# Modulated gated delta-rule attention followed by a top-2 expert feed-forward layer

A Trainium2 kernel in raw Bass, and a series of changes to it. Each change is traced through the code, then its result is given.

The kernel works in three parts. `modulation_and_gates` normalises each of the 8 samples and stores `h`, `rows` and `gates` in DRAM scratch; `attention` runs 16 heads per sample and sums their outputs in `y_acc`; `experts` adds the result, chooses two of six experts and stores the output. Each part gives the sync, scalar, vector, tensor and, in `attention`, Pool queues their own loops, and the queues meet only through semaphores. Several semaphores are raised once at the start, so that a full count is the number of completions plus one, and the helper `wait` skips constant values up to 1. In `attention`, `Step.at` turns a step number and a count per step into the value to wait for, and the vector queue prepares one head while it finishes the one before.

## The inputs

The reference program's inputs, by name, type and shape:

~~~text
L0_attn_hidden_states: float32 [8, 512, 256]
L0_attn_W_qkvz: float32 [12288, 256]
L0_attn_W_ba: float32 [64, 256]
L0_attn_conv_w: float32 [8192, 1, 4]
L0_attn_dt_bias: float32 [32]
L0_attn_A_log: float32 [32]
L0_attn_norm_weight: float32 [128]
L0_attn_W_out: float32 [256, 4096]
L0_ffn_gate_W: float32 [6, 256]
L0_ffn_W1: float32 [6, 256, 176]
L0_ffn_b1: float32 [6, 176]
L0_ffn_W2: float32 [6, 176, 256]
L0_ffn_b2: float32 [6, 256]
L0_c: float32 [8, 256]
L0_wmod: float32 [256, 1536]
~~~

## The kernel

This version passes the check below. Parts that the changes do not touch are left out, as marked.

~~~python
from contextlib import ExitStack
import numpy as np
import concourse.bass as bass
from concourse import mybir
FP = mybir.dt.float32
BF = mybir.dt.bfloat16
U32 = mybir.dt.uint32
ALU = mybir.AluOpType
ACT = mybir.ActivationFunctionType
AX = mybir.AxisListType
P = 128
B, S, D = 8, 512, 256
KT = D // P
KH, VH, DH = 16, 32, 128
CH = 64
NC = S // CH
NIT = B * KH
E, F = 6, 176
FH = F // 2
TAPS = 4
MODS = 6 * KT
SHIFT_A, SCALE_A, GATE_A, SHIFT_B, SCALE_B, GATE_B = range(0, MODS, KT)
BIG = 1e30
LEVELS = 6
Q_G, Q_BETA, Q_EG, Q_W, Q_GL0, Q_GL1 = range(6)
NQ = 6
C_NCEG, C_EG, C_W, C_GL0, C_GL1, C_S2, C_QS = range(7)
PAD = TAPS - 1
def const_columns():
    return [("ident", P), ("mean", P), ("ones", P), ("tri", P), ("blk", P), ("sel0", P), ("sel1", P),
            ("eye", CH), ("bound_t", CH), ("bound_n", CH), ("mask", LEVELS * CH)]
def const_at(name):
    at = 0
    for n, w in const_columns():
        if n == name:
            return at, w
        at += w
    raise KeyError(name)
CONSTS = sum(w for _, w in const_columns())
def constants():
# ... lines 41 to 51 left out
    }
    return np.concatenate([np.asarray(parts[n], np.float32) for n, _ in const_columns()], axis=1)
def over(ap, shape):
    return ap.unsqueeze(2).to_broadcast(shape)
def each(ap, n):
    return ap.unsqueeze(1).to_broadcast([ap.shape[0], n, ap.shape[1]])
def wait(eng, sem, value):
    if not (isinstance(value, int) and value <= 1):
        eng.wait_ge(sem, value)
def modulation_and_gates(nc, io, scratch, const):
    with ExitStack() as ctx:
        def sb(name, shape, dt=FP):
            return ctx.enter_context(nc.sbuf_tensor(name, shape, dt))
        def pb(name):
            return ctx.enter_context(nc.psum_tensor(name, [P, 512], FP))
        def sem(name):
            return ctx.enter_context(nc.semaphore(name))
# ... lines 69 to 92 left out
        p_mod, p_mean, p_var, p_ba, p_g, p_t = (pb(f"p_{n}") for n in ("mod", "mean", "var", "ba", "g", "t"))
        consts_in, x_in, h_out, gates_out = sem("consts_in"), sem("x_in"), sem("h_out"), sem("gates_out")
        silu_done, mod_mm, mod_done, rate_done = sem("silu_done"), sem("mod_mm"), sem("mod_done"), sem("rate_done")
        mean_mm, centred, squared, var_mm = sem("mean_mm"), sem("centred"), sem("squared"), sem("var_mm")
        var_eps, std_done, h_done, ba_mm = sem("var_eps"), sem("std_done"), sem("h_done"), sem("ba_mm")
        exp_b, a_dt, abs_a, exp_a, ea1 = sem("exp_b"), sem("a_dt"), sem("abs_a"), sem("exp_a"), sem("ea1")
        log_a, graw_done, cum_mm, gcum_done = sem("log_a"), sem("graw_done"), sem("cum_mm"), sem("gcum_done")
        passed = sem("passed1")
        exp_g, row_mm, row_done, beta_done = sem("exp_g"), sem("row_mm"), sem("row_done"), sem("beta_done")
        block = ctx.enter_context(nc.Block())
        @block.sync
        def _(sp):
            for counted in (centred, gates_out, h_out):
                sp.sem_inc(counted, 1)
            sp.dma_start(const["all"], io["consts"]).then_inc(consts_in, 16)
            sp.dma_start(const["norm_w"], io["norm_w"]).then_inc(consts_in, 16)
            sp.dma_start(cond[:], io["cond"]).then_inc(consts_in, 16)
            sp.dma_start(wmod[:], io["wmod"]).then_inc(consts_in, 16)
            sp.dma_start(w_ba[:], io["w_ba"]).then_inc(consts_in, 16)
            sp.dma_start(dt_b[:], io["dt_b"]).then_inc(consts_in, 16)
            sp.dma_start(a_log[:], io["a_log"]).then_inc(consts_in, 16)
            with sp.Fori(0, B) as b:
                sp.wait_ge(centred, b + 1)
                sp.sem_inc(passed, 1)
                sp.dma_start(x[:], io["x"][b]).then_inc(x_in, 16)
                sp.wait_ge(h_done, (b + 1) * 2)
                sp.sem_inc(passed, 1)
                sp.dma_start(scratch["h"][b], h[:]).then_inc(h_out, 16)
                sp.wait_ge(row_done, b + 1)
                sp.sem_inc(passed, 1)
                sp.dma_start(scratch["rows"][b].rearrange("h k (c i) -> (k c) h i", i=CH),
                             grow[:].rearrange("p (h i) -> p h i", h=2)).then_inc(gates_out, 16)
                sp.wait_ge(exp_g, (b + 1) * 3)
                sp.sem_inc(passed, 1)
                sp.wait_ge(beta_done, (b + 1) * 3)
                sp.sem_inc(passed, 1)
                sp.dma_start(scratch["gates"][b].rearrange("k p n -> p k n"),
                             gates[:].rearrange("p k q c -> p k (q c)")).then_inc(gates_out, 16)
                sp.wait_ge(h_out, (b + 1) * 16 + 1)
                sp.sem_inc(passed, 1)
                sp.wait_ge(gates_out, (b + 1) * 32 + 1)
                sp.sem_inc(passed, 1)
        @block.scalar
        def _(act):
            act.wait_ge(consts_in, 7 * 16)
            act.activation(silu_c[:], cond[:], ACT.Silu).then_inc(silu_done, 1)
            act.activation(rate[:], a_log[:], ACT.Exp).then_inc(rate_done, 1)
            with act.Fori(0, B) as b:
                act.wait_ge(centred, b + 2)
                act.activation(xsq[:], xc[:], ACT.Square).then_inc(squared, 1)
                act.wait_ge(var_eps, b + 1)
                act.activation(std[:], std[:], ACT.Sqrt).then_inc(std_done, 1)
                act.wait_ge(ba_mm, b + 1)
                raw_b = p_ba[:, 0:2 * KH * NC].rearrange("p (c g k) -> p g k c", c=NC, g=2)[:, 0]
                act.activation(eb[:], raw_b, ACT.Exp, scale=-1.0).then_inc(exp_b, 1)
                act.wait_ge(a_dt, b + 1)
                act.activation(ab[:], aa[:], ACT.Abs).then_inc(abs_a, 1)
                act.wait_ge(abs_a, b + 1)
                act.activation(ea[:], ab[:], ACT.Exp, scale=-1.0).then_inc(exp_a, 1)
                act.wait_ge(ea1, b + 1)
                act.activation(ea[:], ea[:], ACT.Ln).then_inc(log_a, 1)
                act.wait_ge(gcum_done, (b + 1) * 2)
                wait(act, gates_out, b * 32 + 1)
                act.activation(gates[:, :, Q_EG, :], gcum[:].rearrange("p (k c) -> p k c", c=NC), ACT.Exp)\
                   .then_inc(exp_g, 1)
                act.activation(gates[:, :, Q_W, :], gtail[:].rearrange("p (k c) -> p k c", c=NC), ACT.Exp)\
                   .then_inc(exp_g, 1)
                act.activation(gates[:, :, Q_GL0:Q_GL1 + 1, :],
                               p_g[:, 2 * P:4 * P].rearrange("p (q k c) -> p k q c", q=2, c=NC), ACT.Exp)\
                   .then_inc(exp_g, 1)
                act.wait_ge(row_mm, b + 1)
                act.activation(grow[:], p_t[:, 0:P], ACT.Copy).then_inc(row_done, 1)
        @block.vector
        def _(dve):
# ... lines 167 to 194 left out
            with dve.Fori(0, B) as b:
                dve.wait_ge(mean_mm, b + 1)
                dve.tensor_tensor(xc[:], x[:], each(p_mean[:], KT), ALU.subtract).then_inc(centred, 1)
                dve.tensor_copy(modb[:], mod_v[:, b, :]).then_inc(h_done, 1)
                dve.wait_ge(var_mm, b + 1)
                dve.tensor_scalar(std[:], p_var[:], 1e-5, None, ALU.add).then_inc(var_eps, 1)
                dve.wait_ge(std_done, b + 1)
                dve.reciprocal(std[:], std[:]).then_inc(beta_done, 1)
                dve.wait_ge(beta_done, b * 3 + 1)
                dve.tensor_tensor(xc[:], xc[:], each(std[:], KT), ALU.mult).then_inc(beta_done, 1)
                dve.wait_ge(beta_done, b * 3 + 2)
                wait(dve, h_out, b * 16 + 1)
                for kt in range(KT):
                    last = dve.tensor_scalar(h[:, kt, :], xc[:, kt, :], modb[:, SCALE_A + kt:SCALE_A + kt + 1],
                                             modb[:, SHIFT_A + kt:SHIFT_A + kt + 1], ALU.mult, ALU.add)
                last.then_inc(h_done, 1)
                dve.wait_ge(exp_b, b + 1)
                raw_a = p_ba[:, 0:2 * KH * NC].rearrange("p (c g k) -> p g k c", c=NC, g=2)[:, 1]
# ... lines 213 to 216 left out
                dve.tensor_scalar(eb[:], eb[:], 1.0, None, ALU.add).then_inc(graw_done, 1)
                dve.wait_ge(log_a, b + 1)
                dve.scalar_tensor_tensor(aa[:], aa[:], 0.0, ea[:], ALU.max, ALU.add).then_inc(graw_done, 1)
                dve.wait_ge(graw_done, b * 3 + 2)
                dve.scalar_tensor_tensor(graw[:].rearrange("p (k c) -> p k c", c=NC), aa[:], -1.0,
                                         over(rate[:], [P, KH, NC]), ALU.mult, ALU.mult).then_inc(graw_done, 1)
                wait(dve, gates_out, b * 32 + 1)
                dve.reciprocal(gates[:, :, Q_BETA, :], eb[:])
                dve.wait_ge(cum_mm, b + 1)
                dve.tensor_copy(gcum[:], p_g[:, 0:P]).then_inc(gcum_done, 1)
                dve.wait_ge(gcum_done, b * 2 + 1)
                dve.tensor_tensor(gtail[:], p_g[:, P:2 * P], gcum[:], ALU.subtract).then_inc(gcum_done, 1)
                dve.tensor_copy(gates[:, :, Q_G, :], gcum[:].rearrange("p (k c) -> p k c", c=NC))\
                   .then_inc(beta_done, 1)
        @block.tensor
        def _(pe):
            pe.wait_ge(consts_in, 7 * 16)
            pe.wait_ge(silu_done, 1)
            for m in range(MODS):
                for kt in range(KT):
                    last = pe.matmul(p_mod[:, m * B:(m + 1) * B], wmod[:, kt, m * P:(m + 1) * P], silu_c[:, kt, :],
                                     start=(kt == 0), stop=(kt == KT - 1))
            last.then_inc(mod_mm, 1)
            with pe.Fori(0, B) as b:
                pe.wait_ge(x_in, (b + 1) * 16)
                for kt in range(KT):
                    last = pe.matmul(p_mean[:], const["mean"], x[:, kt, :], start=(kt == 0), stop=(kt == KT - 1))
                last.then_inc(mean_mm, 1)
                pe.wait_ge(squared, b + 1)
                for kt in range(KT):
                    last = pe.matmul(p_var[:], const["mean"], xsq[:, kt, :], start=(kt == 0), stop=(kt == KT - 1))
                last.then_inc(var_mm, 1)
                pe.wait_ge(h_done, (b + 1) * 2)
                for c in range(NC):
                    for hh in range(2):
                        for kt in range(KT):
                            last = pe.matmul(p_ba[hh * CH:(hh + 1) * CH, c * 2 * KH:(c + 1) * 2 * KH],
                                             h[:, kt, c * CH:(c + 1) * CH],
                                             w_ba[:, kt, hh * 2 * KH:(hh + 1) * 2 * KH],
                                             start=(kt == 0), stop=(kt == KT - 1))
                last.then_inc(ba_mm, 1)
                pe.wait_ge(graw_done, (b + 1) * 3)
                for n, m in enumerate(("tri", "blk", "sel0", "sel1")):
                    last = pe.matmul(p_g[:, n * P:(n + 1) * P], const[m], graw[:], start=True, stop=True)
                last.then_inc(cum_mm, 1)
                pe.wait_ge(gcum_done, b * 2 + 1)
                pe.transpose(p_t[:, 0:P], gcum[:], const["ident"]).then_inc(row_mm, 1)
def attention(nc, io, scratch, const):
    PK, PQ, PV0, PV1, PZ0, PZ1 = range(6)
    with ExitStack() as ctx:
        def sb(name, shape, dt=FP):
            return ctx.enter_context(nc.sbuf_tensor(name, shape, dt))
        def two(name, shape, dt=FP):
            return [sb(f"{name}{n}", shape, dt) for n in range(2)]
        def pb(name, banks):
            return ctx.enter_context(nc.psum_tensor(name, [P, 512 * banks], FP))
        def sem(name):
            return ctx.enter_context(nc.semaphore(name))
# ... lines 275 to 293 left out
        dec_t, dec_n, a_dec = (sb(n, [P, NC, CH]) for n in ("dec_t", "dec_n", "a_dec"))
        attn = two("attn", [P, NC, P])
        a_full, a_half = sb("a_full", [P, NC, P]), sb("a_half", [P, NC, P], BF)
        k_tok, v_tok = two("k_tok", [P, NC, P]), two("v_tok", [P, NC, P])
        eye_h, ident_h = sb("eye_h", [P, CH], BF), sb("ident_h", [P, P], BF)
        q_h, y_h, e_h = (sb(n, [P, NC, CH], BF) for n in ("q_h", "y_h", "e_h"))
        y_bd, x_bd = sb("y_bd", [P, NC, P], BF), sb("x_bd", [P, NC, P], BF)
        y0, y1, imy = (sb(n, [P, NC, CH]) for n in ("y0", "y1", "imy"))
        inv_t = two("inv_t", [P, NC, P])
        state = two("state", [P, 2 * DH])
        rr, qs_s, vx = (sb(n, [P, DH]) for n in ("rr", "qs_s", "vx"))
# ... lines 305 to 313 left out
        p_x = p_prep[:, 512:1024].bitcast(BF)
        counts = dict(proj=6, pre_done=4, z_done=2, tap=12, kqv=4, sq=1, ss_mm=1, ss_done=1, gsm=11,
                      dec_in=3, dec=2, kk_mm=1, a_dec_done=1, attn_done=1, a_bd=2, a_hf=1, kt_mm=1, k_tok_done=1,
                      vt_mm=1, v_tok_done=1, q_mm=6, x_mm=6, y_mm=5, q_done=6, y_done=6, ybd=6, xbd=6,
                      e_mm=2, n_mm=2, imy_done=2, e_done=2, y1_done=1, inv_done=1,
                      s_mm=7, r_done=7, qs_done=7, t_mm=8, vw0=7, vw1=7, vx_done=8, u_mm=7, o_mm=8,
                      s_done=7, o_done=8, osq=8, osm=4, o_nrm_done=1, ot_mm=1, h_done=1, y_out=1, y_added=1)
        s = {n: sem(f"at_{n}") for n in counts}
        fed = [sem("fed0"), sem("fed1")]
        w_fed = [sem("w_fed0"), sem("w_fed1")]
        init, y_zero, y_store = sem("init"), sem("y_zero"), sem("y_store")
        passed = sem("passed")
        FED = 6 * 16
        block = ctx.enter_context(nc.Block())
        class Step:
            def __init__(self, number, parity, round_):
                self.number, self.p, self.round = number, parity, round_
            def at(self, name, k, back=0):
                return (self.number - back) * counts[name] + k + 1
            def wait(self, eng, name, k=None, back=0):
                wait(eng, s[name], self.at(name, counts[name] if k is None else k, back))
        def mat(t):
            return t[:].rearrange("p c f -> p (c f)")
        SCHEDULE = ("G P0 b0 P1 c0 T0 P2 a1 U0 b1 P3 c1 SQ KK a2 T1 b2 KT c2 U1 L0 a3 VT M1 b3 Y1 c3 P4 M2 a4 b4 Y2 "
                    "c4 M3 a5 Y3 b5 c5 P5 M4 a6 Y4 b6 c6 M5 a7 Y5 b7 c7 E1 N1 E2 ON N2 OY").split()
        def run(emit, eng, j, i):
            for name in SCHEDULE:
                if name[0].islower():
                    if i is not None:
                        emit(name[0], i, int(name[1]))
                elif name in ("ON", "OY"):
                    if i is not None:
                        emit(name, i, 0)
                elif name[1:].isdigit():
                    emit(name[0], j, int(name[1]))
                else:
                    emit(name, j, 0)
        def loop(eng, emit, after_sample=None):
            run(emit, eng, Step(0, 0, 0), None)
            with eng.Fori(0, B) as b:
                with eng.Fori(0, KH // 2) as k2:
                    m = b * (KH // 2) + k2
                    run(emit, eng, Step(m * 2 + 1, 1, m), Step(m * 2, 0, m))
                    run(emit, eng, Step(m * 2 + 2, 0, m + 1), Step(m * 2 + 1, 1, m))
                if after_sample:
                    after_sample(b)
        @block.sync
        def _(sp):
            def feed(j, b, kh, parity):
                for name in ("proj", "pre_done", "tap", "gsm", "dec_in"):
                    wait(sp, s[name], (j - 1) * counts[name] + 1)
                    sp.sem_inc(passed, 1)
                sp.dma_start(w_in[parity][:], io["w_in"][kh]).then_inc(fed[parity], 16)
                sp.dma_start(hid[parity][:], scratch["h"][b]).then_inc(fed[parity], 16)
                sp.dma_start(taps[parity][:], io["taps"][kh]).then_inc(fed[parity], 16)
                sp.dma_start(g_col[parity][:].rearrange("p q c -> p (q c)"), scratch["gates"][b, kh])\
                  .then_inc(fed[parity], 16)
                for hh in range(2):
                    row = scratch["rows"][b, hh, kh, :]
                    sp.dma_start(g_row[parity][hh * CH:(hh + 1) * CH, :, :].rearrange("p c f -> p (c f)"),
                                 row.partition_broadcast(CH)).then_inc(fed[parity], 16)
                wait(sp, s["y_out"], j - 1 + 1)
                sp.sem_inc(passed, 1)
                sp.dma_start(w_out[parity][:], io["w_out"][kh]).then_inc(w_fed[parity], 16)
            feed(0, 0, 0, 0)
            feed(1, 0, 1, 1)
            with sp.Fori(1, KH // 2) as k2:
                feed(k2 * 2, 0, k2 * 2, 0)
                feed(k2 * 2 + 1, 0, k2 * 2 + 1, 1)
            with sp.Fori(1, B) as b:
                with sp.Fori(0, KH // 2) as k2:
                    feed(b * KH + k2 * 2, b, k2 * 2, 0)
                    feed(b * KH + k2 * 2 + 1, b, k2 * 2 + 1, 1)
            feed(NIT, 0, 0, 0)
            sp.wait_ge(w_fed[0], 16 * (NIT // 2 + 1))
            sp.wait_ge(fed[0], FED * (NIT // 2 + 1))
        @block.tensor
        def _(pe):
            pe.wait_ge(init, 1)
            def emit(name, t, n):
# ... lines 394 to 425 left out
                elif name == "VT":
                    t.wait(pe, "kqv", 4)
                    t.wait(pe, "y_added", back=2)
                    for c in range(NC):
                        last = pe.transpose(p_out[:, c * P:(c + 1) * P], v_t[:, c].rearrange("p h i -> p (h i)"),
# ... lines 431 to 458 left out
                elif name == "E":
# ... lines 460 to 464 left out
                    for c in range(NC):
                        last = pe.matmul(p_prep[:, c * CH:(c + 1) * CH], a_full[:, c, :], y[:, c, :],
                                         start=True, stop=True)
                    last.then_inc(s["e_mm"], 1)
# ... lines 469 to 474 left out
                elif name == "N":
# ... lines 476 to 480 left out
                    last.then_inc(s["n_mm"], 1)
                elif name == "a" and n > 0:
                    t.wait(pe, "s_done", n)
                    t.wait(pe, "r_done", n - 1)
# ... lines 485 to 518 left out
                elif name == "OY":
                    t.wait(pe, "h_done")
                    pe.wait_ge(w_fed[p], (t.round + 1) * 16)
                    for o in range(KT):
                        for hh in range(2):
                            last = pe.matmul(p_out[:, o * S:(o + 1) * S], w_out[p][:, hh, o * P:(o + 1) * P],
                                             h_t[:, hh, :], start=(hh == 0), stop=(hh == 1))
                    last.then_inc(s["y_out"], 1)
            loop(pe, emit)
        @block.scalar
# ... lines 529 to 603 left out
        def _(dve):
            dve.wait_ge(init, 1)
            eye = const["eye"]
            def emit(name, t, n):
                p = t.p
                if name == "T":
                    for k in range(PAD):
                        for u in range(2):
                            tile = 2 * n + u
                            if k == 0:
                                t.wait(dve, "pre_done", tile + 1)
                            else:
                                t.wait(dve, "tap", 6 * n + 2 * (k - 1) + u + 1)
# ... lines 617 to 627 left out
                elif name == "KK":
                    kk = p_prep[:].rearrange("p (c f) -> p c f", f=P)
                    t.wait(dve, "kk_mm")
                    t.wait(dve, "dec", 2)
                    t.wait(dve, "a_bd", back=1)
                    dve.tensor_tensor(a_dec[:], kk[:, :, 0:CH], dec_n[:], ALU.mult).then_inc(s["a_dec_done"], 1)
                    t.wait(dve, "o_mm", back=2)
# ... lines 635 to 638 left out
                elif name == "KT":
                    t.wait(dve, "a_bd")
                    t.wait(dve, "q_mm", back=1)
                    for hh in range(2):
                        half = slice(hh * CH, (hh + 1) * CH)
                        last = dve.tensor_copy(a_half[half, :, half], a_full[half, :, half])
                    last.then_inc(s["a_hf"], 1)
                elif name in ("L", "M"):
# ... lines 647 to 665 left out
                elif name == "E":
                    t.wait(dve, "e_mm", n)
                    t.wait(dve, "imy_done", n)
                    dve.tensor_tensor(e_h[:], p_prep[:, 0:512].rearrange("p (c f) -> p c f", f=CH), imy[:],
                                      ALU.add).then_inc(s["e_done"], 1)
                elif name == "N" and n == 1:
                    t.wait(dve, "n_mm", 1)
                    dve.tensor_tensor(y1[:], p_prep[:, 0:512].rearrange("p (c f) -> p c f", f=CH), y0[:],
                                      ALU.add).then_inc(s["y1_done"], 1)
                elif name == "N":
                    t.wait(dve, "n_mm", 2)
                    t.wait(dve, "t_mm", back=2)
                    for hh in range(2):
                        half = slice(hh * CH, (hh + 1) * CH)
                        last = dve.tensor_tensor(inv_t[p][half, :, half],
                                                 p_prep[half, 0:512].rearrange("p (c f) -> p c f", f=CH),
                                                 y1[half], ALU.add)
                    last.then_inc(s["inv_done"], 1)
                elif name == "a" and n > 0:
                    t.wait(dve, "s_mm", n)
                    t.wait(dve, "t_mm", n)
# ... lines 687 to 694 left out
                    last.then_inc(s["r_done"], 1)
                elif name == "b" and n < NC - 1:
                    t.wait(dve, "t_mm", n + 1)
                    t.wait(dve, "u_mm", n)
# ... lines 699 to 723 left out
                elif name == "ON":
                    t.wait(dve, "ot_mm")
                    t.wait(dve, "z_done")
                    t.wait(dve, "y_out", back=1)
                    for hh in range(2):
                        last = dve.scalar_tensor_tensor(
# ... lines 730 to 733 left out
                elif name == "OY":
                    t.wait(dve, "y_out")
                    t.wait(dve, "y_added", back=1)
                    dve.wait_ge(y_zero, t.sample + 1)
                    dve.tensor_tensor(y_acc[:], p_out[:], y_acc[:], ALU.add).then_inc(s["y_added"], 1)
            def spread(t, n, y):
                t.wait(dve, "y_done", n)
                for hh in range(2):
                    half = slice(hh * CH, (hh + 1) * CH)
                    last = dve.tensor_copy(y_bd[half, :, half], y[half])
                last.then_inc(s["ybd"], 1)
# ... lines 745 to 748 left out
                    for u in range(2):
                        cur = Step(m * 2 + u, u, m)
                        cur.sample = b
                        run(emit, dve, Step(m * 2 + 1 + u, 1 - u, m + u), cur)
        @block.gpsimd
        def _(pool):
            for counted in s.values():
                pool.sem_inc(counted, 1)
            for tile in (a_full, attn[0], attn[1], inv_t[0], inv_t[1]):
                pool.memset(tile[:], 0.0)
            for tile in (a_half, y_bd):
                pool.memset(tile[:], 0.0)
            pool.memset(vw[:], 0.0)
            pool.memset(pre[:], 0.0)
            pool.memset(y_acc[:], 0.0).then_inc(y_zero, 1)
            for n, v in enumerate((0.5, -2.0, -1.0)):
                pool.memset(exps[:, n, :], v)
            pool.memset(neg_half[:], -0.5)
# ... lines 767 to 769 left out
            def emit(name, t, n):
# ... lines 771 to 781 left out
                elif name == "SQ":
# ... lines 783 to 787 left out
                    g = g_col[p]
                    t.wait(pool, "y_added", back=2)
                    pool.sem_inc(passed, 1)
                    pool.tensor_copy(out[:, C_EG:C_GL1 + 1, :], g[:, Q_EG:Q_GL1 + 1, :]).then_inc(s["gsm"], 1)
                    t.wait(pool, "ss_done")
                    n16 = norms[:].rearrange("p a c -> p (a c)")
                    pool.tensor_tensor(n16, n16, exps[:, 0, :], ALU.pow).then_inc(s["gsm"], 1)
                    t.wait(pool, "gsm", 2)
                    pool.sem_inc(passed, 1)
                    pool.tensor_scalar(n16, n16, 1e-6, None, ALU.add).then_inc(s["gsm"], 1)
                    t.wait(pool, "gsm", 3)
# ... lines 799 to 803 left out
                    t.wait(pool, "gsm", 5)
                    pool.sem_inc(passed, 1)
                    pool.tensor_scalar(negc[:], cc[:], -1.0, None, ALU.mult).then_inc(s["gsm"], 1)
                    pool.tensor_tensor(cnk[:], cc[:], norms[:, 0, :], ALU.mult).then_inc(s["gsm"], 1)
# ... lines 808 to 812 left out
                    t.wait(pool, "gsm", 10)
                    pool.sem_inc(passed, 1)
                    pool.tensor_scalar(out[:, C_QS, :], inv_q[:], float(DH) ** -0.5, None, ALU.mult)\
                        .then_inc(s["gsm"], 1)
                elif name == "KK":
# ... lines 818 to 820 left out
                    for hh in range(2):
                        half = slice(hh * CH, (hh + 1) * CH)
                        if hh:
                            t.wait(pool, "a_bd", 1)
                        pool.tensor_tensor(a_full[half, :, half], a_dec[half],
                                           over(negc[half], [CH, NC, CH]), ALU.mult).then_inc(s["a_bd"], 1)
                elif name == "Y" and n == LEVELS - 1 or name == "N" and n == 1:
                    y, k = (y0, 1) if name == "Y" else (y1, 2)
                    if k == 1:
                        t.wait(pool, "a_bd")
                        t.wait(pool, "y_done", LEVELS)
                        t.wait(pool, "e_done", back=1)
                    else:
                        t.wait(pool, "y1_done")
                        t.wait(pool, "e_done", 1)
                    pool.tensor_tensor(imy[:], each(const["eye"], NC), y[:], ALU.subtract)\
                        .then_inc(s["imy_done"], 1)
                elif name == "ON":
                    t.wait(pool, "osq")
                    pool.tensor_tensor(o_sc[:], o_ss[:], cols[p][:, C_S2, :], ALU.mult).then_inc(s["osm"], 1)
                    t.wait(pool, "osm", 1)
                    pool.sem_inc(passed, 1)
                    pool.tensor_scalar(o_sc[:], o_sc[:], 1e-6, None, ALU.add).then_inc(s["osm"], 1)
                    t.wait(pool, "osm", 2)
                    pool.tensor_tensor(o_sc[:], o_sc[:], neg_half[:], ALU.pow).then_inc(s["osm"], 1)
                    t.wait(pool, "osm", 3)
                    pool.tensor_tensor(o_sc[:], o_sc[:], cols[p][:, C_QS, :], ALU.mult).then_inc(s["osm"], 1)
                    t.wait(pool, "osm", 4)
                    t.wait(pool, "ot_mm", back=1)
                    pool.tensor_tensor(o_nrm[:], o_tok[:], over(o_sc[:], [P, NC, DH]), ALU.mult)\
                        .then_inc(s["o_nrm_done"], 1)
            def after_sample(b):
                pool.wait_ge(s["y_added"], (b + 1) * KH + 1)
                pool.dma_start(scratch["y"][b], y_acc[:]).then_inc(y_store, 16)
                pool.wait_ge(y_store, (b + 1) * 16)
                pool.sem_inc(passed, 1)
                pool.memset(y_acc[:], 0.0).then_inc(y_zero, 1)
            loop(pool, emit, after_sample)
def experts(nc, io, scratch, const):
    with ExitStack() as ctx:
        def sb(name, shape, dt=FP):
            return ctx.enter_context(nc.sbuf_tensor(name, shape, dt))
        def pb(name):
            return ctx.enter_context(nc.psum_tensor(name, [P, 512], FP))
        def sem(name):
            return ctx.enter_context(nc.semaphore(name))
# ... lines 867 to 883 left out
        p_o = [pb("p_o0"), pb("p_o1")]
        gate_in, x_in, w_got, out_sent = sem("gate_in"), sem("ex_x_in"), sem("w_got"), sem("out_sent")
        summed, mean_mm, centred, squared = sem("summed"), sem("mean2_mm"), sem("centred2"), sem("squared2")
        var_mm, var_eps, std_done, normed = sem("var2_mm"), sem("var2_eps"), sem("std2_done"), sem("normed")
        h_done, pooled, gate_mm, chosen = sem("h2_done"), sem("pooled"), sem("gate_mm"), sem("chosen")
        gstep, exp_done, share_mm, share_done = sem("gstep"), sem("exp_done"), sem("share_mm"), sem("share_done")
        up_mm, gelu_done, w2_done, down_mm = sem("up_mm"), sem("gelu_done"), sem("w2_done"), sem("down_mm")
        biased, out_done, mod_got = sem("biased"), sem("out_done"), sem("mod_got")
        passed = sem("passed2")
        NG = 9
        block = ctx.enter_context(nc.Block())
        @block.sync
        def _(sp):
            for counted in (out_done, out_sent):
                sp.sem_inc(counted, 1)
            sp.dma_start(w_gate[:], io["w_gate"]).then_inc(gate_in, 16)
            with sp.Fori(0, B) as b:
                sp.wait_ge(out_done, b * 2 + 1)
                sp.sem_inc(passed, 1)
                sp.dma_start(x[:], io["x"][b]).then_inc(x_in, 16)
                sp.dma_start(y[:].rearrange("p k t -> p (k t)"), scratch["y"][b]).then_inc(x_in, 16)
                sp.wait_ge(chosen, b + 1)
                sp.sem_inc(passed, 1)
                for k in range(2):
                    e = sp.value_load(top_at[0:1, k:k + 1], min_val=0, max_val=E - 1)
                    sp.dma_start(w1[k][:], io["w1"][e]).then_inc(w_got, 16)
                    sp.dma_start(w2[k][:], io["w2"][e]).then_inc(w_got, 16)
                    sp.dma_start(b1[k][:], io["b1"][e]).then_inc(w_got, 16)
                    sp.dma_start(b2[k][:], io["b2"][e]).then_inc(w_got, 16)
                sp.wait_ge(out_done, (b + 1) * 2 + 1)
                sp.sem_inc(passed, 1)
                sp.dma_start(io["out"][b], out_t[:]).then_inc(out_sent, 16)
            sp.wait_ge(out_sent, B * 16 + 1)
        @block.scalar
        def _(act):
            with act.Fori(0, B) as b:
                act.wait_ge(centred, b + 1)
                act.activation(xsq[:], xc[:], ACT.Square).then_inc(squared, 1)
                act.wait_ge(var_eps, b + 1)
                act.activation(std[:], std[:], ACT.Sqrt).then_inc(std_done, 1)
                act.wait_ge(gstep, b * NG + 3)
                act.activation(prob[:], logit[:], ACT.Exp, bias=stat[:, 1:2], accum_out=stat[:, 2:3])\
                   .then_inc(exp_done, 1)
                act.wait_ge(w_got, (b + 1) * 128)
                for n in range(4):
                    act.wait_ge(up_mm, b * 4 + n + 1)
                    act.activation(act_t[:, n, :], p_h[n % 2][0:FH, :], ACT.Gelu, bias=b1[n // 2][:, n % 2:n % 2 + 1])\
                       .then_inc(gelu_done, 1)
        @block.vector
        def _(dve):
            dve.memset(logit[:], -BIG)
            with dve.Fori(0, B) as b:
# ... lines 936 to 942 left out
                dve.wait_ge(mean_mm, b + 1)
                dve.tensor_tensor(xc[:], x[:], each(p_mean[:], KT), ALU.subtract).then_inc(centred, 1)
                dve.wait_ge(var_mm, b + 1)
                dve.tensor_scalar(std[:], p_var[:], 1e-5, None, ALU.add).then_inc(var_eps, 1)
# ... lines 947 to 967 left out
                dve.wait_ge(gstep, b * NG + 5)
                dve.sem_inc(passed, 1)
                dve.max(top[:], prob[:]).then_inc(gstep, 1)
                dve.wait_ge(gstep, b * NG + 6)
                dve.sem_inc(passed, 1)
                dve.max_index(top_at[:], top[:], prob[:]).then_inc(chosen, 1)
                dve.reduce_sum(stat[:, 0:1], top[:, 0:2], AX.X).then_inc(gstep, 1)
# ... lines 975 to 984 left out
                last.then_inc(w2_done, 1)
                dve.tensor_scalar(b2w[:], b2[0][:], share_all[:, 0:1], None, ALU.mult).then_inc(share_done, 1)
                dve.wait_ge(share_done, b * 2 + 2)
                dve.scalar_tensor_tensor(b2w[:], b2[1][:], share_all[:, 1:2], b2w[:], ALU.mult, ALU.add)\
                   .then_inc(biased, 1)
                dve.wait_ge(biased, b * 3 + 1)
                wait(dve, out_sent, b * 16 + 1)
                for o in range(KT):
                    dve.wait_ge(down_mm, b * KT + o + 1)
                    dve.tensor_scalar(out_t[:, o, :], p_o[o][:], b2w[:, o:o + 1], modb[:, GATE_B + o:GATE_B + o + 1],
                                      ALU.add, ALU.mult).then_inc(biased, 1)
                for o in range(KT):
                    dve.wait_ge(biased, b * 3 + 2 + o)
                    dve.tensor_tensor(out_t[:, o, :], out_t[:, o, :], x[:, o, :], ALU.add).then_inc(out_done, 1)
        @block.tensor
        def _(pe):
            pe.wait_ge(gate_in, 16)
            with pe.Fori(0, B) as b:
                pe.wait_ge(summed, b + 1)
                for kt in range(KT):
                    last = pe.matmul(p_mean[:], const["mean"], x[:, kt, :], start=(kt == 0), stop=(kt == KT - 1))
                last.then_inc(mean_mm, 1)
                pe.wait_ge(squared, b + 1)
                for kt in range(KT):
                    last = pe.matmul(p_var[:], const["mean"], xsq[:, kt, :], start=(kt == 0), stop=(kt == KT - 1))
                last.then_inc(var_mm, 1)
                pe.wait_ge(pooled, b + 1)
                for kt in range(KT):
                    last = pe.matmul(p_gate[0:1, 0:E], h_sum[:, kt:kt + 1], w_gate[:, kt, :],
                                     start=(kt == 0), stop=(kt == KT - 1))
                last.then_inc(gate_mm, 1)
                pe.wait_ge(gstep, (b + 1) * NG)
                pe.matmul(p_share[:, 0:2], const["ones"][0:1, :], share[:], start=True, stop=True).then_inc(share_mm, 1)
                pe.wait_ge(w_got, (b + 1) * 128)
                for n in range(4):
                    if n >= 2:
                        pe.wait_ge(gelu_done, b * 4 + n - 1)
                    for kt in range(KT):
                        last = pe.matmul(p_h[n % 2][0:FH, :], w1[n // 2][:, kt, (n % 2) * FH:(n % 2 + 1) * FH],
                                         h[:, kt, :], start=(kt == 0), stop=(kt == KT - 1))
                    last.then_inc(up_mm, 1)
                pe.wait_ge(w2_done, b + 1)
                pe.wait_ge(gelu_done, (b + 1) * 4)
                for o in range(KT):
                    for n in range(4):
                        last = pe.matmul(p_o[o][:], w2[n // 2][:, n % 2, o * P:(o + 1) * P], act_t[:, n, :],
                                         start=(n == 0), stop=(n == 3))
                    last.then_inc(down_mm, 1)
def build(nc, io):
    scratch = {
        "h": nc.dram_tensor("h_scratch", [B, P, KT, S], FP).ap(),
        "rows": nc.dram_tensor("rows_scratch", [B, 2, KH, NC * CH], FP).ap(),
        "gates": nc.dram_tensor("gates_scratch", [B, KH, P, NQ * NC], FP).ap(),
        "y": nc.dram_tensor("y_scratch", [B, P, KT * S], FP).ap(),
    }
    with ExitStack() as ctx:
        consts = ctx.enter_context(nc.sbuf_tensor("consts", [P, CONSTS], FP))
        norm_w = ctx.enter_context(nc.sbuf_tensor("norm_w", [P, 1], FP))
        mod = ctx.enter_context(nc.sbuf_tensor("mod", [P, B, MODS], FP))
# ... lines 1044 to 1050 left out
def tiles(a, axis_last):
    return np.ascontiguousarray(a.reshape(KT, P, axis_last).transpose(1, 0, 2))
def kernel(L0_attn_hidden_states, L0_attn_W_qkvz, L0_attn_W_ba, L0_attn_conv_w, L0_attn_dt_bias, L0_attn_A_log,
           L0_attn_norm_weight, L0_attn_W_out, L0_ffn_gate_W, L0_ffn_W1, L0_ffn_b1, L0_ffn_W2, L0_ffn_b2, L0_c,
# ... lines 1055 to 1068 left out
    def by_half(v):
        return np.repeat(arr(v).reshape(KH, 2).T, CH, axis=0)
    arrays = {
        "consts": constants(),
# ... lines 1073 to 1085 left out
    for name, a in arrays.items():
        ins[f"in_{name}"] = np.ascontiguousarray(a)
        io[name] = nc.dram_tensor(f"in_{name}", ins[f"in_{name}"].shape, FP, kind="ExternalInput").ap()
    io["out"] = nc.dram_tensor("out", [B, P, KT, S], FP, kind="ExternalOutput").ap()
    build(nc, io)
    r = run_bass_kernel_spmd(nc, [ins], core_ids=[0])
    return np.ascontiguousarray(r.results[0]["out"].transpose(0, 3, 2, 1)).reshape(B, S, D)
~~~

## The check

Each version is built for the chip and then run in the instruction-level simulator with its race detector on. The run must end, and the outputs must be finite and agree with the reference within bounds. A version can fail by a data race (a PSUM bank conflict among them), a semaphore race, a deadlock, NaN or inf, wrong values, a read of memory that it has not written, or a refusal by the build. The simulator fills memory that was never written with NaN and refuses most reads of bytes that still belong to an earlier tile.

## Change 1, to the kernel above

~~~diff
--- before.py
+++ after.py
@@ -112,7 +112,7 @@
             sp.dma_start(dt_b[:], io["dt_b"]).then_inc(consts_in, 16)
             sp.dma_start(a_log[:], io["a_log"]).then_inc(consts_in, 16)
             with sp.Fori(0, B) as b:
-                sp.wait_ge(centred, b + 1)
+                sp.wait_ge(centred, b * 1)
                 sp.sem_inc(passed, 1)
                 sp.dma_start(x[:], io["x"][b]).then_inc(x_in, 16)
                 sp.wait_ge(h_done, (b + 1) * 2)
@@ -128,9 +128,9 @@
                 sp.sem_inc(passed, 1)
                 sp.dma_start(scratch["gates"][b].rearrange("k p n -> p k n"),
                              gates[:].rearrange("p k q c -> p k (q c)")).then_inc(gates_out, 16)
-                sp.wait_ge(h_out, (b + 1) * 16 + 1)
+                sp.wait_ge(h_out, (b + 1) * 16)
                 sp.sem_inc(passed, 1)
-                sp.wait_ge(gates_out, (b + 1) * 32 + 1)
+                sp.wait_ge(gates_out, (b + 1) * 32)
                 sp.sem_inc(passed, 1)
         @block.scalar
         def _(act):
@@ -138,7 +138,7 @@
             act.activation(silu_c[:], cond[:], ACT.Silu).then_inc(silu_done, 1)
             act.activation(rate[:], a_log[:], ACT.Exp).then_inc(rate_done, 1)
             with act.Fori(0, B) as b:
-                act.wait_ge(centred, b + 2)
+                act.wait_ge(centred, b + 1)
                 act.activation(xsq[:], xc[:], ACT.Square).then_inc(squared, 1)
                 act.wait_ge(var_eps, b + 1)
                 act.activation(std[:], std[:], ACT.Sqrt).then_inc(std_done, 1)
~~~

The change lowers by one the `centred` waits on the sync and scalar queues and the sync queue's two closing waits on `h_out` and `gates_out`, and leaves the opening `sem_inc` on all three semaphores. Two things are to be checked: whether the `Square` activation reads `xc` only after the same sample's subtract has finished, and whether the closing waits pass only once the stores of `h`, `grow` and `gates` have landed.

`centred` is raised once by `sp.sem_inc(counted, 1)` ahead of every load, and then once per sample by the vector queue's subtract into `xc`. The subtract of sample b brings it to b + 2. The scalar queue now asks `act.wait_ge(centred, b + 1)`, which is 1 in sample 0, and the opening increment alone supplies that. Before it the queue only waits for `consts_in` and issues `Silu` and `Exp`. The subtract stands behind `mean_mm`, which needs `silu_done`, 24 modulation matmuls and the load of `x`. Nothing orders it before `Square`, which reads an `xc` that was never written.

The store of `h` adds 16 and the two stores on `gates_out` add 32, on top of the opening 1. The closing waits therefore pass with 15 of 16 and 31 of 32 increments, so they no longer prove that the stores have landed. This is met later: the first store of `h` needs `h_done`, which follows `std_done`, and the scalar queue issues that after `Square`.

Verdict: it reads memory that it has not written, or goes out of bounds.

Result: the version read memory that it had not written, or went out of bounds.

~~~text
RuntimeError: Attempt to read data for sbuf tensor xc (id: 19) accessed memory that's uninitialized
~~~

## Change 2, to the kernel above

~~~diff
--- before.py
+++ after.py
@@ -850,7 +850,7 @@
                     pool.tensor_tensor(o_nrm[:], o_tok[:], over(o_sc[:], [P, NC, DH]), ALU.mult)\
                         .then_inc(s["o_nrm_done"], 1)
             def after_sample(b):
-                pool.wait_ge(s["y_added"], (b + 1) * KH + 1)
+                pool.wait_ge(s["y_added"], (b + 1) * KH)
                 pool.dma_start(scratch["y"][b], y_acc[:]).then_inc(y_store, 16)
                 pool.wait_ge(y_store, (b + 1) * 16)
                 pool.sem_inc(passed, 1)
@@ -894,11 +894,9 @@
         block = ctx.enter_context(nc.Block())
         @block.sync
         def _(sp):
-            for counted in (out_done, out_sent):
-                sp.sem_inc(counted, 1)
             sp.dma_start(w_gate[:], io["w_gate"]).then_inc(gate_in, 16)
             with sp.Fori(0, B) as b:
-                sp.wait_ge(out_done, b * 2 + 1)
+                sp.wait_ge(out_done, b * 2)
                 sp.sem_inc(passed, 1)
                 sp.dma_start(x[:], io["x"][b]).then_inc(x_in, 16)
                 sp.dma_start(y[:].rearrange("p k t -> p (k t)"), scratch["y"][b]).then_inc(x_in, 16)
~~~

The change lowers the `y_added` wait in `after_sample` by one, removes the opening `sem_inc` on `out_done` and `out_sent` in `experts`, and lowers the first `out_done` wait by one. Two things are to be checked: whether `y_acc` holds every head's contribution when its DMA to `scratch["y"]` starts, and whether every remaining wait on `out_done` and `out_sent` names a count that is reached by then.

Pool's opening loop raises every semaphore in `s` once, `y_added` included, and each vector add into `y_acc` raises it once more. With KH = 16 heads the full count for sample 0 is 17. The new wait asks `(b + 1) * KH`, which is 16: the opening one and 15 adds. Pool has already met 16 in `SQ` of step 16, where `back=2` gives 14 + 1 + 1.

Pool then stores `y_acc`, waits for `y_store` and clears `y_acc` with a memset that raises `y_zero` to 2. The sixteenth add waits for `y_zero` at `t.sample + 1`, which is 1 in sample 0 and was met by the opening memset. Nothing orders that add's read of `y_acc` against the clearing memset, nor the store after the add.

A second fault sits in `experts`: `out_done` can reach at most 2 in sample 0, while `sp.wait_ge(out_done, (b + 1) * 2 + 1)` asks 3. `experts` comes after `attention`, each in a Block of its own, so the `y_acc` race is met first.

Verdict: it fails with a data race.

Result: the version failed with a data race.

~~~text
RaceCondition: Single-core race (core 0)
READ(y_acc) without proper synchronization with prior op WRITE(y_acc) which is Pool instruction #426, but this READ is only synchronized with Pool instructions through #424.
Prior Instruction I-3679 :  PL Memset out=[dt.float32@y_acc_set:[[1024, 128], [1, 1024]]] mode=Const constant=0  update:S[y_zero]++1
Current Instruction I-3306 : DVE TensorTensor wait:S[y_zero]>=R[DVE_tmp_2979] out=[dt.float32@y_acc_set:[[1024, 128], [1, 1024]]] in=[dt.float32@p_out_set:[[1024, 128], [1, 1024]], dt.float32@y_acc_set:[[1024, 128], [1, 1024]]] op=AluOpType.add  update:S[at_y_added]++1
~~~

## Change 3, to the kernel above

~~~diff
--- before.py
+++ after.py
@@ -894,11 +894,9 @@
         block = ctx.enter_context(nc.Block())
         @block.sync
         def _(sp):
-            for counted in (out_done, out_sent):
-                sp.sem_inc(counted, 1)
             sp.dma_start(w_gate[:], io["w_gate"]).then_inc(gate_in, 16)
             with sp.Fori(0, B) as b:
-                sp.wait_ge(out_done, b * 2 + 1)
+                sp.wait_ge(out_done, b * 2)
                 sp.sem_inc(passed, 1)
                 sp.dma_start(x[:], io["x"][b]).then_inc(x_in, 16)
                 sp.dma_start(y[:].rearrange("p k t -> p (k t)"), scratch["y"][b]).then_inc(x_in, 16)
@@ -910,10 +908,10 @@
                     sp.dma_start(w2[k][:], io["w2"][e]).then_inc(w_got, 16)
                     sp.dma_start(b1[k][:], io["b1"][e]).then_inc(w_got, 16)
                     sp.dma_start(b2[k][:], io["b2"][e]).then_inc(w_got, 16)
-                sp.wait_ge(out_done, (b + 1) * 2 + 1)
+                sp.wait_ge(out_done, (b + 1) * 2)
                 sp.sem_inc(passed, 1)
                 sp.dma_start(io["out"][b], out_t[:]).then_inc(out_sent, 16)
-            sp.wait_ge(out_sent, B * 16 + 1)
+            sp.wait_ge(out_sent, B * 16)
         @block.scalar
         def _(act):
             with act.Fori(0, B) as b:
@@ -988,7 +986,7 @@
                 dve.scalar_tensor_tensor(b2w[:], b2[1][:], share_all[:, 1:2], b2w[:], ALU.mult, ALU.add)\
                    .then_inc(biased, 1)
                 dve.wait_ge(biased, b * 3 + 1)
-                wait(dve, out_sent, b * 16 + 1)
+                wait(dve, out_sent, b * 16)
                 for o in range(KT):
                     dve.wait_ge(down_mm, b * KT + o + 1)
                     dve.tensor_scalar(out_t[:, o, :], p_o[o][:], b2w[:, o:o + 1], modb[:, GATE_B + o:GATE_B + o + 1],
~~~

The change removes the opening `sem_inc` on `out_done` and `out_sent` in `experts` and lowers by one the printed waits on these two semaphores. Two things are to be checked: whether `out_done` reaches `(b + 1) * 2` only when both adds into `out_t` have finished, and whether the `out_sent` wait at `b * 16` keeps `out_t` from being rewritten before its previous store has landed.

Each sample ends with two vector adds into `out_t`, one for each `o` in `range(KT)` with KT = 2, and each raises `out_done` by one when it completes. The count now starts at 0, so the adds through sample b make 2(b + 1). The sync queue asks `sp.wait_ge(out_done, (b + 1) * 2)` before the store, so both halves of `out_t` are final when it reads them. The wait at `b * 2` asks 0 in sample 0; in later samples it repeats the count that the previous store already needed.

One store per sample adds 16 to `out_sent`. In sample 0 the vector queue asks 0, and no store exists yet. In sample b it asks `b * 16`, every increment of the b earlier stores. Sample b's own store cannot fill in for a missing one, because it waits for adds that stand behind this very wait. So `tensor_scalar` rewrites `out_t` only after the previous store has landed. The final wait, `B * 16`, is 128, all 8 stores.

Verdict: it passes the check.

Result: the version passed the check.

## Change 4, on top of change 3

~~~diff
--- before.py
+++ after.py
@@ -56,7 +56,7 @@
 def each(ap, n):
     return ap.unsqueeze(1).to_broadcast([ap.shape[0], n, ap.shape[1]])
 def wait(eng, sem, value):
-    if not (isinstance(value, int) and value <= 1):
+    if not (isinstance(value, int) and value <= 0):
         eng.wait_ge(sem, value)
 def modulation_and_gates(nc, io, scratch, const):
     with ExitStack() as ctx:
@@ -102,8 +102,6 @@
         block = ctx.enter_context(nc.Block())
         @block.sync
         def _(sp):
-            for counted in (centred, gates_out, h_out):
-                sp.sem_inc(counted, 1)
             sp.dma_start(const["all"], io["consts"]).then_inc(consts_in, 16)
             sp.dma_start(const["norm_w"], io["norm_w"]).then_inc(consts_in, 16)
             sp.dma_start(cond[:], io["cond"]).then_inc(consts_in, 16)
@@ -112,7 +110,7 @@
             sp.dma_start(dt_b[:], io["dt_b"]).then_inc(consts_in, 16)
             sp.dma_start(a_log[:], io["a_log"]).then_inc(consts_in, 16)
             with sp.Fori(0, B) as b:
-                sp.wait_ge(centred, b + 1)
+                sp.wait_ge(centred, b * 1)
                 sp.sem_inc(passed, 1)
                 sp.dma_start(x[:], io["x"][b]).then_inc(x_in, 16)
                 sp.wait_ge(h_done, (b + 1) * 2)
@@ -128,9 +126,9 @@
                 sp.sem_inc(passed, 1)
                 sp.dma_start(scratch["gates"][b].rearrange("k p n -> p k n"),
                              gates[:].rearrange("p k q c -> p k (q c)")).then_inc(gates_out, 16)
-                sp.wait_ge(h_out, (b + 1) * 16 + 1)
+                sp.wait_ge(h_out, (b + 1) * 16)
                 sp.sem_inc(passed, 1)
-                sp.wait_ge(gates_out, (b + 1) * 32 + 1)
+                sp.wait_ge(gates_out, (b + 1) * 32)
                 sp.sem_inc(passed, 1)
         @block.scalar
         def _(act):
@@ -138,7 +136,7 @@
             act.activation(silu_c[:], cond[:], ACT.Silu).then_inc(silu_done, 1)
             act.activation(rate[:], a_log[:], ACT.Exp).then_inc(rate_done, 1)
             with act.Fori(0, B) as b:
-                act.wait_ge(centred, b + 2)
+                act.wait_ge(centred, b + 1)
                 act.activation(xsq[:], xc[:], ACT.Square).then_inc(squared, 1)
                 act.wait_ge(var_eps, b + 1)
                 act.activation(std[:], std[:], ACT.Sqrt).then_inc(std_done, 1)
@@ -152,7 +150,7 @@
                 act.wait_ge(ea1, b + 1)
                 act.activation(ea[:], ea[:], ACT.Ln).then_inc(log_a, 1)
                 act.wait_ge(gcum_done, (b + 1) * 2)
-                wait(act, gates_out, b * 32 + 1)
+                wait(act, gates_out, b * 32)
                 act.activation(gates[:, :, Q_EG, :], gcum[:].rearrange("p (k c) -> p k c", c=NC), ACT.Exp)\
                    .then_inc(exp_g, 1)
                 act.activation(gates[:, :, Q_W, :], gtail[:].rearrange("p (k c) -> p k c", c=NC), ACT.Exp)\
@@ -203,7 +201,7 @@
                 dve.wait_ge(beta_done, b * 3 + 1)
                 dve.tensor_tensor(xc[:], xc[:], each(std[:], KT), ALU.mult).then_inc(beta_done, 1)
                 dve.wait_ge(beta_done, b * 3 + 2)
-                wait(dve, h_out, b * 16 + 1)
+                wait(dve, h_out, b * 16)
                 for kt in range(KT):
                     last = dve.tensor_scalar(h[:, kt, :], xc[:, kt, :], modb[:, SCALE_A + kt:SCALE_A + kt + 1],
                                              modb[:, SHIFT_A + kt:SHIFT_A + kt + 1], ALU.mult, ALU.add)
@@ -220,7 +218,7 @@
                 dve.wait_ge(graw_done, b * 3 + 2)
                 dve.scalar_tensor_tensor(graw[:].rearrange("p (k c) -> p k c", c=NC), aa[:], -1.0,
                                          over(rate[:], [P, KH, NC]), ALU.mult, ALU.mult).then_inc(graw_done, 1)
-                wait(dve, gates_out, b * 32 + 1)
+                wait(dve, gates_out, b * 32)
                 dve.reciprocal(gates[:, :, Q_BETA, :], eb[:])
                 dve.wait_ge(cum_mm, b + 1)
                 dve.tensor_copy(gcum[:], p_g[:, 0:P]).then_inc(gcum_done, 1)
@@ -329,7 +327,7 @@
             def __init__(self, number, parity, round_):
                 self.number, self.p, self.round = number, parity, round_
             def at(self, name, k, back=0):
-                return (self.number - back) * counts[name] + k + 1
+                return (self.number - back) * counts[name] + k
             def wait(self, eng, name, k=None, back=0):
                 wait(eng, s[name], self.at(name, counts[name] if k is None else k, back))
         def mat(t):
@@ -361,7 +359,7 @@
         def _(sp):
             def feed(j, b, kh, parity):
                 for name in ("proj", "pre_done", "tap", "gsm", "dec_in"):
-                    wait(sp, s[name], (j - 1) * counts[name] + 1)
+                    wait(sp, s[name], (j - 1) * counts[name])
                     sp.sem_inc(passed, 1)
                 sp.dma_start(w_in[parity][:], io["w_in"][kh]).then_inc(fed[parity], 16)
                 sp.dma_start(hid[parity][:], scratch["h"][b]).then_inc(fed[parity], 16)
@@ -372,7 +370,7 @@
                     row = scratch["rows"][b, hh, kh, :]
                     sp.dma_start(g_row[parity][hh * CH:(hh + 1) * CH, :, :].rearrange("p c f -> p (c f)"),
                                  row.partition_broadcast(CH)).then_inc(fed[parity], 16)
-                wait(sp, s["y_out"], j - 1 + 1)
+                wait(sp, s["y_out"], j - 1)
                 sp.sem_inc(passed, 1)
                 sp.dma_start(w_out[parity][:], io["w_out"][kh]).then_inc(w_fed[parity], 16)
             feed(0, 0, 0, 0)
@@ -752,9 +750,7 @@
                         run(emit, dve, Step(m * 2 + 1 + u, 1 - u, m + u), cur)
         @block.gpsimd
         def _(pool):
-            for counted in s.values():
-                pool.sem_inc(counted, 1)
-            for tile in (a_full, attn[0], attn[1], inv_t[0], inv_t[1]):
+            for n, tile in enumerate((a_full, attn[0], attn[1], inv_t[0], inv_t[1])):
                 pool.memset(tile[:], 0.0)
             for tile in (a_half, y_bd):
                 pool.memset(tile[:], 0.0)
@@ -827,7 +823,6 @@
                 elif name == "Y" and n == LEVELS - 1 or name == "N" and n == 1:
                     y, k = (y0, 1) if name == "Y" else (y1, 2)
                     if k == 1:
-                        t.wait(pool, "a_bd")
                         t.wait(pool, "y_done", LEVELS)
                         t.wait(pool, "e_done", back=1)
                     else:
@@ -850,7 +845,7 @@
                     pool.tensor_tensor(o_nrm[:], o_tok[:], over(o_sc[:], [P, NC, DH]), ALU.mult)\
                         .then_inc(s["o_nrm_done"], 1)
             def after_sample(b):
-                pool.wait_ge(s["y_added"], (b + 1) * KH + 1)
+                pool.wait_ge(s["y_added"], (b + 1) * KH)
                 pool.dma_start(scratch["y"][b], y_acc[:]).then_inc(y_store, 16)
                 pool.wait_ge(y_store, (b + 1) * 16)
                 pool.sem_inc(passed, 1)
~~~

The change drops the opening increments in `modulation_and_gates` and `attention`, lowers the matching waits and the threshold in `wait` by one, and removes the Pool wait on `a_bd` before `imy` is first written. Two things are to be checked: whether each lowered wait still stands for the same producer's completion, first steps included, and whether the remaining waits before that `imy` write order everything the `a_bd` wait ordered.

`Step.at` now returns `(self.number - back) * counts[name] + k`, and the semaphores start at 0 instead of 1, so each value names as many completions as it did. `kk_mm` of step 0 was asked at 2 with one given in advance; it is now asked at 1, and the helper issues that wait because it skips only `value <= 0`. A `back=1` wait in step 0 gives at most 0, stands for no earlier step and is skipped, as its old value, at most 1, was. Outside `Step`, `Square` asks b + 1 subtracts, `gates_out` asks `b * 32` for two stores of 16 per sample, and `after_sample` asks 16 adds per sample. All are full counts.

`a_bd` is raised by Pool's own two writes of `a_full` in `KK`. The first `imy` write has `const["eye"]`, `y0` and `imy` as operands, so `a_full` is not involved. The vector copy in `KT`, which reads `a_full`, keeps its own `t.wait(dve, "a_bd")`. The printed waits on `imy_done`, in the vector queue's `E`, stand behind it, so what follows them there still follows both writes of `a_full`. `y_done` at LEVELS covers all six counts of the step, and `e_done` with `back=1` covers both earlier reads of `imy`.

Verdict: it passes the check.

Result: the version passed the check.

## Change 5, to the kernel above

~~~diff
--- before.py
+++ after.py
@@ -152,7 +152,7 @@
                 act.wait_ge(ea1, b + 1)
                 act.activation(ea[:], ea[:], ACT.Ln).then_inc(log_a, 1)
                 act.wait_ge(gcum_done, (b + 1) * 2)
-                wait(act, gates_out, b * 32 + 1)
+                wait(act, gates_out, b * 32)
                 act.activation(gates[:, :, Q_EG, :], gcum[:].rearrange("p (k c) -> p k c", c=NC), ACT.Exp)\
                    .then_inc(exp_g, 1)
                 act.activation(gates[:, :, Q_W, :], gtail[:].rearrange("p (k c) -> p k c", c=NC), ACT.Exp)\
@@ -203,7 +203,7 @@
                 dve.wait_ge(beta_done, b * 3 + 1)
                 dve.tensor_tensor(xc[:], xc[:], each(std[:], KT), ALU.mult).then_inc(beta_done, 1)
                 dve.wait_ge(beta_done, b * 3 + 2)
-                wait(dve, h_out, b * 16 + 1)
+                wait(dve, h_out, b * 16)
                 for kt in range(KT):
                     last = dve.tensor_scalar(h[:, kt, :], xc[:, kt, :], modb[:, SCALE_A + kt:SCALE_A + kt + 1],
                                              modb[:, SHIFT_A + kt:SHIFT_A + kt + 1], ALU.mult, ALU.add)
@@ -220,7 +220,7 @@
                 dve.wait_ge(graw_done, b * 3 + 2)
                 dve.scalar_tensor_tensor(graw[:].rearrange("p (k c) -> p k c", c=NC), aa[:], -1.0,
                                          over(rate[:], [P, KH, NC]), ALU.mult, ALU.mult).then_inc(graw_done, 1)
-                wait(dve, gates_out, b * 32 + 1)
+                wait(dve, gates_out, b * 32)
                 dve.reciprocal(gates[:, :, Q_BETA, :], eb[:])
                 dve.wait_ge(cum_mm, b + 1)
                 dve.tensor_copy(gcum[:], p_g[:, 0:P]).then_inc(gcum_done, 1)
~~~

The change lowers by one the scalar and vector queues' waits on `gates_out` and the vector queue's wait on `h_out`, and leaves the opening `sem_inc` on both semaphores. Two things are to be checked: whether the previous sample's store of `gates` has landed before the `Exp` activations and the `reciprocal` write `gates`, and whether the previous store of `h` has landed before `tensor_scalar` rewrites `h`.

With the opening 1, `gates_out` stands at `b * 32 + 1` once both stores of each earlier sample have landed. The scalar and vector queues now ask `b * 32`, one short, so these waits alone admit a store with one increment missing. The sync queue, however, still closes sample b - 1 with the full counts: `(b + 1) * 16 + 1` on `h_out` and `(b + 1) * 32 + 1` on `gates_out`, taken at b - 1. Only then does it issue the load of `x` for sample b. The tensor queue waits for that load through `x_in`, raises `mean_mm`, and the vector queue waits for `mean_mm` before its subtract. The scalar queue waits for that subtract at `centred`, b + 2. Both the `Exp` activations and the `reciprocal` thus follow the landed store of `gates`.

The same path serves `h`: `tensor_scalar` stands after the vector wait on `mean_mm`, hence after the sync queue's full wait for the previous store of `h`. In sample 0 the lowered values are 0, and no store has been issued that could still be reading.

Verdict: it passes the check.

Result: the version passed the check.
